# A change to a kernel

A Trainium2 kernel in Tile for eight cores. Each change is traced through the code before it is run; then its result is given, and at the end why.

## The inputs

From the reference program:

~~~python
kernel_name = 'mk_seq_postln_d1_jaxref_r8_86fc22'
~~~

The reference program's inputs, by name, type and shape, before any split over the cores:

~~~text
L0_attn_x: bfloat16 [16, 256, 128]
L0_attn_wq: bfloat16 [128, 128]
L0_attn_bq: bfloat16 [128]
L0_attn_wk: bfloat16 [128, 128]
L0_attn_bk: bfloat16 [128]
L0_attn_wv: bfloat16 [128, 128]
L0_attn_bv: bfloat16 [128]
L0_attn_wo: bfloat16 [128, 128]
L0_attn_bo: bfloat16 [128]
L0_ffn_Wg: bfloat16 [128, 8]
L0_ffn_W1: bfloat16 [8, 128, 256]
L0_ffn_b1: bfloat16 [8, 256]
L0_ffn_W2: bfloat16 [8, 256, 128]
L0_ffn_b2: bfloat16 [8, 128]
~~~

## The kernel

This version passes the check below.

~~~python
import math
from contextlib import ExitStack
import ml_dtypes
import numpy as np
from concourse import bass, mybir
F32 = mybir.dt.float32
BF16 = mybir.dt.bfloat16
I32 = mybir.dt.int32
ACT = mybir.ActivationFunctionType
ALU = mybir.AluOpType
AX = mybir.AxisListType
PSUM = bass.MemoryType.PSUM
D, H, HD, S, E, HID = 128, 16, 8, 256, 8, 256
SCALE = 1.0 / math.sqrt(HD)
LIMIT = 1e25
def input_shard_spec():
    return {"L0_attn_x": (("core_a", "core_b", "hbm"), None, None)}
def _constants():
    p = np.arange(128)
    ident = np.eye(128)
    f = (p % HD) // 2
    inv = 1.0 / 10000.0 ** (2.0 * f / HD)
    ang = inv[:, None] * np.arange(S)[None, :]
    cos = np.cos(ang)
    sin = np.sin(ang) * np.where(p % 2 == 0, -1.0, 1.0)[:, None]
    hm = (((p % 32) // HD)[:, None] == np.arange(4)[None, :]).astype(np.float64)
    return np.concatenate([ident, cos, sin, hm], axis=1).astype(ml_dtypes.bfloat16)
def kernel(tc, ins, outs):
    nc = tc.nc
    x, out = ins["L0_attn_x"], outs[0]
    consts = nc.inline_tensor(_constants(), name="attn_consts")
    with ExitStack() as es:
        cp = es.enter_context(tc.tile_pool(name="const", bufs=1))
        wp = es.enter_context(tc.tile_pool(name="work", bufs=2))
        pp = es.enter_context(tc.tile_pool(name="probs", bufs=4))
        hp_ = es.enter_context(tc.tile_pool(name="hid", bufs=4))
        sc_ps = es.enter_context(tc.tile_pool(name="sc_ps", bufs=2, space=PSUM))
        av_ps = es.enter_context(tc.tile_pool(name="av_ps", bufs=1, space=PSUM))
        m_ps = es.enter_context(tc.tile_pool(name="m_ps", bufs=1, space=PSUM))
        h_ps = es.enter_context(tc.tile_pool(name="h_ps", bufs=2, space=PSUM))
        nc.scalar.preload_act_table_set("natural_log_exp_and_others")
        def row(ap):
            return ap.rearrange("(o d) -> o d", o=1)
        x_sb = cp.tile([128, 2, 2, D], BF16, name="x_sb")
        nc.sync.dma_start(out=x_sb[:, 0], in_=x[0].rearrange("(p t) d -> p t d", t=2))
        cst = cp.tile([128, 128 + 512 + 4], BF16, name="cst")
        nc.scalar.dma_start(out=cst[:, 0:128], in_=consts[:, 0:128])
        wqk = cp.tile([128, 2, 2, D], BF16, name="wqk")
        nc.sync.dma_start(out=wqk[:, 1, 0, :], in_=ins["L0_attn_wk"][:, :])
        nc.scalar.dma_start(out=wqk[:, 0, 0, :], in_=ins["L0_attn_wq"][:, :])
        nc.sync.dma_start(out=cst[:, 128:], in_=consts[:, 128:])
        nc.scalar.dma_start(out=x_sb[:, 1], in_=x[1].rearrange("(p t) d -> p t d", t=2))
        brow = cp.tile([128, 2, 2, D], BF16, name="brow")
        nc.vector.memset(brow[:], 0.0)
        nc.gpsimd.dma_start(out=brow[0:1, 1, 0, :], in_=row(ins["L0_attn_bk"]))
        nc.gpsimd.dma_start(out=brow[0:1, 0, 0, :], in_=row(ins["L0_attn_bq"]))
        e0 = cp.tile([128, 256], BF16, name="e0")
        nc.vector.memset(e0[:], 0.0)
        nc.vector.memset(e0[0:1, :], 1.0)
        rows = cp.tile([128, 2 * D + E * D], BF16, name="rows")
        nc.vector.memset(rows[:], 0.0)
        wv = cp.tile([128, D], BF16, name="wv")
        nc.sync.dma_start(out=wv[:], in_=ins["L0_attn_wv"][:, :])
        nc.gpsimd.dma_start(out=rows[0:1, 0:D], in_=row(ins["L0_attn_bv"]))
        nc.gpsimd.dma_start(out=rows[0:1, D : 2 * D], in_=row(ins["L0_attn_bo"]))
        nc.gpsimd.dma_start(
            out=rows[0:1, 2 * D :], in_=ins["L0_ffn_b2"].rearrange("(o e) d -> o (e d)", o=1)
        )
        wo = cp.tile([128, D], BF16, name="wo")
        nc.sync.dma_start(out=wo[:], in_=ins["L0_attn_wo"][:, :])
        w1 = cp.tile([128, E, HID], BF16, name="w1")
        w1r = cp.tile([128, E, HID], BF16, name="w1r")
        wg = cp.tile([128, E], BF16, name="wg")
        wgr = cp.tile([128, E], BF16, name="wgr")
        nc.vector.memset(wg[:], 0.0)
        W1, Wg = ins["L0_ffn_W1"], ins["L0_ffn_Wg"]
        nc.sync.dma_start(out=w1[0:127], in_=W1[:, 1:128, :].rearrange("e d h -> d e h"))
        nc.sync.dma_start(out=w1[127:128], in_=ins["L0_ffn_b1"].rearrange("(o e) h -> o e h", o=1))
        nc.sync.dma_start(
            out=w1r[0:127], in_=W1[:, 0:1, :].rearrange("e d h -> d e h").to_broadcast([127, E, HID])
        )
        nc.sync.dma_start(out=wg[0:127], in_=Wg[1:128, :])
        nc.sync.dma_start(out=wgr[0:127], in_=Wg[0:1, :].to_broadcast([127, E]))
        w2 = cp.tile([128, E, 2, D], BF16, name="w2")
        nc.sync.dma_start(out=w2[:], in_=ins["L0_ffn_W2"].rearrange("e (p c) d -> p e c d", c=2))
        eps = cp.tile([128, 1], F32, name="eps")
        nc.vector.memset(eps[:], 1e-5)
        ones = cp.tile([128, 1], BF16, name="ones")
        nc.vector.memset(ones[:], 1.0)
        ident = cst[:, 0:128]
        rope = cst[:, 128:640].rearrange("p (t s) -> p t s", t=2)
        hmask = cst[:, 640:644]
        hm32 = cp.tile([128, 4], F32, name="hm32")
        nc.vector.tensor_copy(hm32[:], hmask)
        v_aug = cp.tile([128, 4, H, HD + 1], BF16, name="v_aug")
        nc.gpsimd.memset(v_aug[:], 1.0)
        for src in (wqk, brow):
            v = src[:].rearrange("p n t (m two) -> p n t m two", two=2)
            for a in range(2):
                nc.vector.tensor_copy(v[:, :, 1, :, a], v[:, :, 0, :, 1 - a])
        x1 = [cp.tile([128, 2, D + 1], BF16, name=f"x1_{b}") for b in range(2)]
        x1T = [cp.tile([128, 2, 128], BF16, name=f"x1T{b}") for b in range(2)]
        gate = [cp.tile([128, 2, E], F32, name=f"gate{b}") for b in range(2)]
        for b in range(2):
            nc.vector.memset(x1[b][:, :, D : D + 1], 1.0)
        yout = [cp.tile([128, 2, D], BF16, name=f"yout{b}") for b in range(2)]
        stat = cp.tile([128, 4], F32, name="stat")
        xT = [cp.tile([128, S], BF16, name=f"xT{b}") for b in range(2)]
        qrot, kmask = [None, None], [None, None]
        def project(b):
            xt_ps = m_ps.tile([128, 2, 128], BF16, name=f"xt_ps{b}", tag="m")
            for t in range(2):
                nc.tensor.transpose(xt_ps[:, t, :], x_sb[:, b, t, :], ident)
            xv = xT[b][:].rearrange("d (p t) -> d t p", t=2)
            nc.scalar.copy(xv, xt_ps[:])
            rot = [None, None]
            for n in (1, 0):
                ps = h_ps.tile([128, 2, S], F32, name=f"qk_ps{b}{n}", tag="h")
                for w in range(2):
                    nc.tensor.matmul(ps[:, w, :], lhsT=wqk[:, n, w, :], rhs=xT[b][:], start=(w == 0), stop=False)
                for w in range(2):
                    nc.tensor.matmul(ps[:, w, :], lhsT=brow[:, n, w, :], rhs=e0[:], start=False, stop=(w == 1))
                t2 = wp.tile([128, 2, S], BF16, name=f"t2_{b}{n}", tag="t2")
                nc.vector.tensor_tensor(t2[:], ps[:], rope, op=ALU.mult)
                r = cp.tile([128, S], BF16, name=f"rot{b}{n}")
                nc.vector.tensor_tensor(r[:], t2[:, 0, :], t2[:, 1, :], op=ALU.add)
                rot[n] = r
                if n == 1:
                    km = cp.tile([128, 4, S], BF16, name=f"kmask{b}")
                    for j in range(4):
                        eng = nc.vector if b == 1 or j < 2 else nc.gpsimd
                        eng.tensor_scalar(km[:, j, :], r[:], hm32[:, j : j + 1], None, op0=ALU.mult)
            qrot[b], kmask[b] = rot[0], km
            vps = m_ps.tile([128, 2, D], F32, name=f"v_ps{b}", tag="m")
            for t in range(2):
                nc.tensor.matmul(
                    vps[:, t, :], lhsT=xT[b][:, 128 * t : 128 * t + 128], rhs=wv[:], start=(t == 0), stop=False
                )
                nc.tensor.matmul(vps[:, t, :], lhsT=e0[:, 0:128], rhs=rows[:, 0:D], start=False, stop=(t == 1))
            nc.scalar.copy(
                v_aug[:, 2 * b : 2 * b + 2, :, 0:HD], vps[:].rearrange("p t (h d) -> p t h d", d=HD)
            )
        def attention(b, nm="", negmax=None):
            av = av_ps.tile([128, 2, H, HD + 1], F32, name=f"av{nm}{b}", tag="av")
            for j in range(4):
                for half in range(2):
                    sc = sc_ps.tile([128, 2, 512], F32, name=f"sc{nm}{b}{j}{half}", tag="sc")
                    for u in range(2):
                        i = 2 * half + u
                        rs = slice(32 * i, 32 * i + 32)
                        h = 4 * i + j
                        for kt in range(2):
                            dst = sc[:, u, 256 * kt : 256 * kt + 256 - 128 * kt]
                            nc.tensor.matmul(
                                dst,
                                lhsT=kmask[b][rs, j, 128 * kt : 128 * kt + 128],
                                rhs=qrot[b][rs, 128 * kt : 256],
                                start=True,
                                stop=negmax is None,
                            )
                            if negmax is not None:
                                nc.tensor.matmul(
                                    dst,
                                    lhsT=ident[0:16, h : h + 1].to_broadcast([16, 128]),
                                    rhs=negmax[:, 128 * kt : 256],
                                    start=False,
                                    stop=True,
                                )
                    pr = pp.tile([128, 2, 384], BF16, name=f"pr{nm}{b}{j}{half}", tag="pr")
                    nc.scalar.activation(pr[:], sc[:, :, 0:384], ACT.Exp, scale=SCALE)
                    diag = pr[:].rearrange("p u (k q) -> p u k q", q=128)[:, :, 0:3:2, :]
                    nc.gpsimd.affine_select(
                        diag, diag, [[0, 2], [0, 2], [1, 128]], ALU.is_ge, 0.0, base=0, channel_multiplier=-1
                    )
                    for u in range(2):
                        h = 4 * (2 * half + u) + j
                        for t in range(2):
                            nc.tensor.matmul(
                                av[0:64, t, h, :], lhsT=pr[:, u, t:128:2], rhs=v_aug[:, 2 * b, h, :],
                                start=True, stop=True,
                            )
                            nc.tensor.matmul(
                                av[64:128, t, h, :], lhsT=pr[:, u, 128 + t : 256 : 2], rhs=v_aug[:, 2 * b, h, :],
                                start=True, stop=False,
                            )
                            nc.tensor.matmul(
                                av[64:128, t, h, :], lhsT=pr[:, u, 256 + t : 384 : 2], rhs=v_aug[:, 2 * b + 1, h, :],
                                start=False, stop=True,
                            )
            return av
        def layernorm(src_of, dst_of, nm):
            st = wp.tile([128, 2, 6], F32, name=f"st{nm}", tag="st")
            mv = wp.tile([128, 2, 2], F32, name=f"mv{nm}", tag="mv")
            for t in range(2):
                nc.vector.bn_stats(st[:, t, :], src_of(t))
            for t in range(2):
                nc.vector.bn_aggr(mv[:, t, :], st[:, t, :])
            rs = wp.tile([128, 2], F32, name=f"rs{nm}", tag="rs")
            nc.scalar.activation(rs[:], mv[:, :, 1], ACT.Ln, bias=eps[:])
            nc.scalar.activation(rs[:], rs[:], ACT.Exp, scale=-0.5)
            for t in range(2):
                nc.vector.tensor_scalar(
                    dst_of(t), src_of(t), mv[:, t, 0:1], rs[:, t : t + 1], op0=ALU.subtract, op1=ALU.mult
                )
        def finish_attention(b, av, nm=""):
            rec = wp.tile([128, 2, H], F32, name=f"rec{nm}{b}", tag="rec")
            nc.vector.reciprocal(rec[:], av[:, :, :, HD])
            att = wp.tile([128, 2, H, HD], BF16, name=f"att{nm}{b}", tag="att")
            nc.vector.tensor_tensor(
                att[:], av[:, :, :, 0:HD], rec[:].unsqueeze(3).to_broadcast([128, 2, H, HD]), op=ALU.mult
            )
            if not nm:
                nc.vector.reduce_max(stat[:, 2 * b : 2 * b + 1], av[:, :, :, HD], axis=AX.XY)
                nc.vector.reduce_max(stat[:, 2 * b + 1 : 2 * b + 2], rec[:], axis=AX.XY)
            at_ps = m_ps.tile([128, 2, 128], BF16, name=f"at_ps{nm}{b}", tag="m")
            for t in range(2):
                nc.tensor.transpose(at_ps[:, t, :], att[:, t].rearrange("p h d -> p (h d)"), ident)
            aT = wp.tile([128, 2, 128], BF16, name=f"aT{nm}{b}", tag="aT")
            nc.vector.tensor_copy(aT[:], at_ps[:])
            z_ps = m_ps.tile([128, 2, D], F32, name=f"z_ps{nm}{b}", tag="m")
            for t in range(2):
                nc.tensor.matmul(z_ps[:, t, :], lhsT=ident, rhs=x_sb[:, b, t, :], start=(t == 0), stop=False)
                nc.tensor.matmul(z_ps[:, t, :], lhsT=e0[:, 0:128], rhs=rows[:, D : 2 * D], start=False, stop=False)
            for t in range(2):
                nc.tensor.matmul(z_ps[:, t, :], lhsT=aT[:, t, :], rhs=wo[:], start=False, stop=(t == 1))
            layernorm(lambda t: z_ps[:, t, :], lambda t: x1[b][:, t, 0:D], f"a{nm}{b}")
            x1_ps = m_ps.tile([128, 2, 128], BF16, name=f"x1_ps{nm}{b}", tag="m")
            for t in range(2):
                nc.tensor.transpose(x1_ps[:, t, :], x1[b][:, t, 1 : D + 1], ident)
            nc.vector.tensor_copy(x1T[b][:], x1_ps[:])
            lg_ps = m_ps.tile([128, 2, E], F32, name=f"lg_ps{nm}{b}", tag="m")
            for t in range(2):
                nc.tensor.matmul(lg_ps[:, t, :], lhsT=x1T[b][:, t, :], rhs=wg[:], start=(t == 0), stop=(t == 1))
            m8 = wp.tile([128, 2, 8], F32, name=f"m8{nm}{b}", tag="m8")
            for t in range(2):
                nc.vector.max(m8[:, t, :], lg_ps[:, t, :])
            d8 = wp.tile([128, 2, E], F32, name=f"d8{nm}{b}", tag="d8")
            nc.vector.tensor_tensor(d8[:], lg_ps[:], m8[:, :, 0:1].to_broadcast([128, 2, E]), op=ALU.subtract)
            mk = wp.tile([128, 2, E], F32, name=f"mk{nm}{b}", tag="mk")
            nc.vector.tensor_tensor(mk[:], lg_ps[:], m8[:, :, 1:2].to_broadcast([128, 2, E]), op=ALU.is_ge)
            nc.scalar.activation(d8[:], d8[:], ACT.Exp)
            s = gate[b]
            nc.vector.tensor_tensor(s[:], d8[:], mk[:], op=ALU.mult)
            ss = wp.tile([128, 2], F32, name=f"ss{nm}{b}", tag="ss")
            nc.vector.reduce_sum(ss[:], s[:], axis=AX.X)
            nc.vector.reciprocal(ss[:], ss[:])
            nc.vector.tensor_tensor(s[:], s[:], ss[:].unsqueeze(2).to_broadcast([128, 2, E]), op=ALU.mult)
        def experts(b, big, nm=""):
            n = 2 if big else 1
            xt = x1T[b][:].rearrange("p t s -> p (t s)")
            prod = wp.tile([128, 2, E, D], BF16, name=f"prod{nm}{b}", tag="prod")
            for g in range(2):
                yp = []
                for t in range(2):
                    if big:
                        y = h_ps.tile([128, 4, D], F32, name=f"y{nm}{b}{g}{t}", tag="h")
                    else:
                        y = h_ps.tile([128, 4, D], F32, name=f"y{nm}{b}{g}{t}", tag="h")
                    nc.tensor.matmul(
                        y[:].rearrange("p e d -> p (e d)"), lhsT=e0[:, 0:128],
                        rhs=rows[:, 2 * D + 512 * g : 2 * D + 512 * g + 512], start=True, stop=False,
                    )
                    yp.append(y)
                for ee in range(0, 4, n):
                    pool, tag = (sc_ps, "sc") if big else (m_ps, "m")
                    hp = pool.tile([128, n, 2, S], F32, name=f"h{nm}{b}{g}{ee}", tag=tag)
                    hs = hp_.tile([128, n, 2, S], BF16, name=f"hs{nm}{b}{g}{ee}", tag="hs")
                    for k in range(n):
                        e = 4 * g + ee + k
                        for c in range(2):
                            nc.tensor.matmul(
                                hp[:, k, c, :], lhsT=w1[:, e, c::2], rhs=xt, start=(c == 0), stop=(c == 1)
                            )
                    if big:
                        nc.scalar.activation(hs[:], hp[:], ACT.Relu)
                    else:
                        nc.vector.tensor_scalar(hs[:], hp[:], 0.0, None, op0=ALU.max)
                    for k in range(n):
                        e = 4 * g + ee + k
                        for t in range(2):
                            for c in range(2):
                                nc.tensor.matmul(
                                    yp[t][:, ee + k, :], lhsT=hs[:, k, c, 128 * t : 128 * t + 128],
                                    rhs=w2[:, e, c, :], start=False, stop=(ee + k == 3 and c == 1),
                                )
                for t in range(2):
                    nc.vector.tensor_tensor(
                        prod[:, t, 4 * g : 4 * g + 4, :], yp[t][:],
                        gate[b][:, t, 4 * g : 4 * g + 4].unsqueeze(2).to_broadcast([128, 4, D]), op=ALU.mult,
                    )
            acc = m_ps.tile([128, 2, D], F32, name=f"acc{nm}{b}", tag="m")
            for t in range(2):
                nc.tensor.matmul(acc[:, t, :], lhsT=ident, rhs=x1[b][:, t, 0:D], start=(t == 0), stop=False)
            for t in range(2):
                for e in range(E):
                    nc.tensor.matmul(
                        acc[:, t, :], lhsT=ident, rhs=prod[:, t, e, :], start=False, stop=(t == 1 and e == E - 1)
                    )
            layernorm(lambda t: acc[:, t, :], lambda t: yout[b][:, t, :], f"b{nm}{b}")
        def negated_row_max(b):
            neg = wp.tile([128, 128], BF16, name=f"neg{b}", tag="neg")
            nc.gpsimd.memset(neg[:], 0.0)
            nc.gpsimd.affine_select(
                neg[:], neg[:], [[-1, 128]], ALU.is_ge, -1e30, base=0, channel_multiplier=1
            )
            mx = wp.tile([128, 2, H], F32, name=f"mx{b}", tag="mx")
            for i in range(4):
                rs = slice(32 * i, 32 * i + 32)
                for j in range(4):
                    for qt in range(2):
                        sc = m_ps.tile([128, 256], F32, name=f"mxs{b}{i}{j}{qt}", tag="m")
                        n = 128 * (qt + 1)
                        nc.tensor.matmul(
                            sc[:, 0:n], lhsT=qrot[b][rs, 128 * qt : 128 * qt + 128], rhs=kmask[b][rs, j, 0:n],
                            start=True, stop=False,
                        )
                        nc.tensor.matmul(sc[:, n - 128 : n], lhsT=ident, rhs=neg[:], start=False, stop=True)
                        nc.vector.reduce_max(mx[:, qt, 4 * i + j : 4 * i + j + 1], sc[:, 0:n], axis=AX.X)
            nm = wp.tile([128, 2, H], BF16, name=f"nm{b}", tag="nm")
            nc.vector.tensor_scalar(nm[:], mx[:], -1.0, None, op0=ALU.mult)
            nmT_ps = m_ps.tile([16, 2, 128], BF16, name=f"nmT_ps{b}", tag="m")
            for qt in range(2):
                nc.tensor.transpose(nmT_ps[:, qt, :], nm[:, qt, :], ident)
            nmT = wp.tile([16, 256], BF16, name=f"nmT{b}", tag="nmT")
            nc.vector.tensor_copy(nmT[:], nmT_ps[:].rearrange("h q s -> h (q s)"))
            return nmT
        project(0)
        project(1)
        nc.vector.tensor_tensor(wg[0:127], wg[0:127], wgr[0:127], op=ALU.subtract)
        nc.vector.tensor_tensor(w1[0:127], w1[0:127], w1r[0:127], op=ALU.subtract)
        av0 = attention(0)
        av1 = attention(1)
        finish_attention(0, av0)
        finish_attention(1, av1)
        good = cp.tile([128, 4], BF16, name="good")
        nc.vector.tensor_scalar(good[:], stat[:], LIMIT, None, op0=ALU.is_le)
        n_ps = m_ps.tile([1, 4], F32, name="n_ps", tag="m")
        nc.tensor.matmul(n_ps[:], lhsT=ones[:], rhs=good[:], start=True, stop=True)
        cnt = cp.tile([1, 1], I32, name="cnt")
        with nc.allow_low_precision("exact small integers"):
            nc.vector.reduce_sum(cnt[:], n_ps[:], axis=AX.X)
        flag = nc.values_load(cnt[0:1, 0:1], min_val=0, max_val=512)
        experts(0, False)
        with tc.If(flag < 512, preferred_fallthrough_block=False):
            for b in range(2):
                av = attention(b, "s", negated_row_max(b)[:])
                finish_attention(b, av, "s")
                if b == 0:
                    experts(0, False, "s")
        experts(1, True)
        for b in range(2):
            every = cp.tile([128, 8, 2, D], BF16, name=f"every{b}")
            with tc.collective(replica_groups=[list(range(8))], shared_outs=[every[:]], sems=1) as cc:
                (recv,) = cc.sems
                inc = cc.remote_dma_broadcast_einops(
                    every[:], yout[b][:], remote_sem=recv, repeat="R p t f -> S p R t f"
                )
                cc.wait_inc(recv, inc, acquire=[every[:]])
            nc.sync.dma_start(
                out=out.rearrange("(r b) (p t) d -> b p r t d", b=2, t=2)[b], in_=every[:]
            )
~~~

## The check

Each version is built for the chip and then run in the instruction-level simulator with its race detector on. The run must end, and the outputs must be finite and agree with the reference within bounds. A version can fail by a data race, a semaphore race, a deadlock, NaN or inf, wrong values, a read of memory that it has not written, or a refusal by the build. The simulator fills memory that was never written with NaN and refuses most reads of bytes that still belong to an earlier tile. Tile gives a tile its slot at its first write; tiles of one tag take their slots in the order in which the code first writes them, while other ready work may be reordered; a deadlock over slots is found when the kernel is built.

## Change 1, to the kernel above

~~~diff
--- before.py
+++ after.py
@@ -24,7 +24,7 @@
     cos = np.cos(ang)
     sin = np.sin(ang) * np.where(p % 2 == 0, -1.0, 1.0)[:, None]
     hm = (((p % 32) // HD)[:, None] == np.arange(4)[None, :]).astype(np.float64)
-    return np.concatenate([ident, cos, sin, hm], axis=1).astype(ml_dtypes.bfloat16)
+    return np.concatenate([cos, sin, hm, ident], axis=1).astype(ml_dtypes.bfloat16)
 def kernel(tc, ins, outs):
     nc = tc.nc
     x, out = ins["L0_attn_x"], outs[0]
@@ -32,40 +32,42 @@
     with ExitStack() as es:
         cp = es.enter_context(tc.tile_pool(name="const", bufs=1))
         wp = es.enter_context(tc.tile_pool(name="work", bufs=2))
-        pp = es.enter_context(tc.tile_pool(name="probs", bufs=4))
-        hp_ = es.enter_context(tc.tile_pool(name="hid", bufs=4))
-        sc_ps = es.enter_context(tc.tile_pool(name="sc_ps", bufs=2, space=PSUM))
+        hid = es.enter_context(tc.tile_pool(name="hid", bufs=4))
+        sc_ps = es.enter_context(tc.tile_pool(name="sc_ps", bufs=1, space=PSUM))
         av_ps = es.enter_context(tc.tile_pool(name="av_ps", bufs=1, space=PSUM))
         m_ps = es.enter_context(tc.tile_pool(name="m_ps", bufs=1, space=PSUM))
         h_ps = es.enter_context(tc.tile_pool(name="h_ps", bufs=2, space=PSUM))
+        y_ps = es.enter_context(tc.tile_pool(name="y_ps", bufs=1, space=PSUM))
         nc.scalar.preload_act_table_set("natural_log_exp_and_others")
         def row(ap):
             return ap.rearrange("(o d) -> o d", o=1)
         x_sb = cp.tile([128, 2, 2, D], BF16, name="x_sb")
-        nc.sync.dma_start(out=x_sb[:, 0], in_=x[0].rearrange("(p t) d -> p t d", t=2))
-        cst = cp.tile([128, 128 + 512 + 4], BF16, name="cst")
-        nc.scalar.dma_start(out=cst[:, 0:128], in_=consts[:, 0:128])
+        cst = cp.tile([128, 644], BF16, name="cst")
         wqk = cp.tile([128, 2, 2, D], BF16, name="wqk")
-        nc.sync.dma_start(out=wqk[:, 1, 0, :], in_=ins["L0_attn_wk"][:, :])
-        nc.scalar.dma_start(out=wqk[:, 0, 0, :], in_=ins["L0_attn_wq"][:, :])
-        nc.sync.dma_start(out=cst[:, 128:], in_=consts[:, 128:])
-        nc.scalar.dma_start(out=x_sb[:, 1], in_=x[1].rearrange("(p t) d -> p t d", t=2))
         brow = cp.tile([128, 2, 2, D], BF16, name="brow")
         nc.vector.memset(brow[:], 0.0)
+        nc.sync.dma_start(out=x_sb[:, 0], in_=x[0].rearrange("(p t) d -> p t d", t=2))
+        nc.scalar.dma_start(out=wqk[:, 1, 0, :], in_=ins["L0_attn_wk"][:, :])
         nc.gpsimd.dma_start(out=brow[0:1, 1, 0, :], in_=row(ins["L0_attn_bk"]))
+        nc.sync.dma_start(out=wqk[:, 0, 0, :], in_=ins["L0_attn_wq"][:, :])
         nc.gpsimd.dma_start(out=brow[0:1, 0, 0, :], in_=row(ins["L0_attn_bq"]))
+        nc.sync.dma_start(out=cst[:, 0:516], in_=consts[:, 0:516])
+        nc.sync.dma_start(out=x_sb[:, 1], in_=x[1].rearrange("(p t) d -> p t d", t=2))
+        ident_t = cp.tile([128, 128], BF16, name="ident")
+        ident = ident_t[:]
+        nc.vector.memset(ident, 1.0)
+        nc.gpsimd.affine_select(ident, ident, [[-1, 128]], ALU.is_equal, 0.0, base=0, channel_multiplier=1)
         e0 = cp.tile([128, 256], BF16, name="e0")
         nc.vector.memset(e0[:], 0.0)
         nc.vector.memset(e0[0:1, :], 1.0)
-        rows = cp.tile([128, 2 * D + E * D], BF16, name="rows")
+        rows = cp.tile([128, 2 * D], BF16, name="rows")
         nc.vector.memset(rows[:], 0.0)
+        b2 = cp.tile([128, D], BF16, name="b2")
+        nc.vector.memset(b2[:], 0.0)
         wv = cp.tile([128, D], BF16, name="wv")
         nc.sync.dma_start(out=wv[:], in_=ins["L0_attn_wv"][:, :])
         nc.gpsimd.dma_start(out=rows[0:1, 0:D], in_=row(ins["L0_attn_bv"]))
         nc.gpsimd.dma_start(out=rows[0:1, D : 2 * D], in_=row(ins["L0_attn_bo"]))
-        nc.gpsimd.dma_start(
-            out=rows[0:1, 2 * D :], in_=ins["L0_ffn_b2"].rearrange("(o e) d -> o (e d)", o=1)
-        )
         wo = cp.tile([128, D], BF16, name="wo")
         nc.sync.dma_start(out=wo[:], in_=ins["L0_attn_wo"][:, :])
         w1 = cp.tile([128, E, HID], BF16, name="w1")
@@ -83,21 +85,27 @@
         nc.sync.dma_start(out=wgr[0:127], in_=Wg[0:1, :].to_broadcast([127, E]))
         w2 = cp.tile([128, E, 2, D], BF16, name="w2")
         nc.sync.dma_start(out=w2[:], in_=ins["L0_ffn_W2"].rearrange("e (p c) d -> p e c d", c=2))
+        nc.sync.dma_start(out=b2[0:E, :], in_=ins["L0_ffn_b2"][:, :])
         eps = cp.tile([128, 1], F32, name="eps")
         nc.vector.memset(eps[:], 1e-5)
         ones = cp.tile([128, 1], BF16, name="ones")
         nc.vector.memset(ones[:], 1.0)
-        ident = cst[:, 0:128]
-        rope = cst[:, 128:640].rearrange("p (t s) -> p t s", t=2)
-        hmask = cst[:, 640:644]
+        rope = cst[:, 0:512].rearrange("p (t s) -> p t s", t=2)
+        hmask = cst[:, 512:516]
         hm32 = cp.tile([128, 4], F32, name="hm32")
-        nc.vector.tensor_copy(hm32[:], hmask)
         v_aug = cp.tile([128, 4, H, HD + 1], BF16, name="v_aug")
         nc.gpsimd.memset(v_aug[:], 1.0)
-        for src in (wqk, brow):
-            v = src[:].rearrange("p n t (m two) -> p n t m two", two=2)
+        probs = [cp.tile([128, 2, 512], BF16, name=f"probs{i}") for i in range(4)]
+        for t in probs:
+            nc.gpsimd.memset(t[:, :, 0:128], 0.0)
+        gpad = [cp.tile([128, 2, 128], BF16, name=f"gpad{b}") for b in range(2)]
+        for t in gpad:
+            nc.gpsimd.memset(t[:], 0.0)
+        for src, n in ((brow, 1), (wqk, 1), (brow, 0), (wqk, 0)):
+            v = src[:, n].rearrange("p t (m two) -> p t m two", two=2)
             for a in range(2):
-                nc.vector.tensor_copy(v[:, :, 1, :, a], v[:, :, 0, :, 1 - a])
+                nc.vector.tensor_copy(v[:, 1, :, a], v[:, 0, :, 1 - a])
+        nc.vector.tensor_copy(hm32[:], hmask)
         x1 = [cp.tile([128, 2, D + 1], BF16, name=f"x1_{b}") for b in range(2)]
         x1T = [cp.tile([128, 2, 128], BF16, name=f"x1T{b}") for b in range(2)]
         gate = [cp.tile([128, 2, E], F32, name=f"gate{b}") for b in range(2)]
@@ -107,12 +115,11 @@
         stat = cp.tile([128, 4], F32, name="stat")
         xT = [cp.tile([128, S], BF16, name=f"xT{b}") for b in range(2)]
         qrot, kmask = [None, None], [None, None]
-        def project(b):
+        def project_qk(b):
             xt_ps = m_ps.tile([128, 2, 128], BF16, name=f"xt_ps{b}", tag="m")
             for t in range(2):
                 nc.tensor.transpose(xt_ps[:, t, :], x_sb[:, b, t, :], ident)
-            xv = xT[b][:].rearrange("d (p t) -> d t p", t=2)
-            nc.scalar.copy(xv, xt_ps[:])
+            nc.scalar.copy(xT[b][:].rearrange("d (p t) -> d t p", t=2), xt_ps[:])
             rot = [None, None]
             for n in (1, 0):
                 ps = h_ps.tile([128, 2, S], F32, name=f"qk_ps{b}{n}", tag="h")
@@ -127,10 +134,11 @@
                 rot[n] = r
                 if n == 1:
                     km = cp.tile([128, 4, S], BF16, name=f"kmask{b}")
-                    for j in range(4):
-                        eng = nc.vector if b == 1 or j < 2 else nc.gpsimd
-                        eng.tensor_scalar(km[:, j, :], r[:], hm32[:, j : j + 1], None, op0=ALU.mult)
+                    nc.vector.tensor_scalar(km[:, 0, :], r[:], hm32[:, 0:1], None, op0=ALU.mult)
             qrot[b], kmask[b] = rot[0], km
+            for j in range(1, 4):
+                nc.vector.tensor_scalar(km[:, j, :], rot[1][:], hm32[:, j : j + 1], None, op0=ALU.mult)
+        def project_v(b):
             vps = m_ps.tile([128, 2, D], F32, name=f"v_ps{b}", tag="m")
             for t in range(2):
                 nc.tensor.matmul(
@@ -140,54 +148,51 @@
             nc.scalar.copy(
                 v_aug[:, 2 * b : 2 * b + 2, :, 0:HD], vps[:].rearrange("p t (h d) -> p t h d", d=HD)
             )
-        def attention(b, nm="", negmax=None):
-            av = av_ps.tile([128, 2, H, HD + 1], F32, name=f"av{nm}{b}", tag="av")
+        turn = [0]
+        def attention(b, av, sc, nm="", negmax=None):
             for j in range(4):
                 for half in range(2):
-                    sc = sc_ps.tile([128, 2, 512], F32, name=f"sc{nm}{b}{j}{half}", tag="sc")
+                    par = turn[0] % 2
+                    pr = probs[turn[0] % 4]
+                    turn[0] += 1
                     for u in range(2):
                         i = 2 * half + u
                         rs = slice(32 * i, 32 * i + 32)
                         h = 4 * i + j
-                        for kt in range(2):
-                            dst = sc[:, u, 256 * kt : 256 * kt + 256 - 128 * kt]
+                        c0 = 768 * par + 384 * u
+                        parts = [(c0, 1, 128, 256), (c0 + 128, 0, 0, 256)]
+                        if par == 1 and u == 0:
+                            parts = [parts[0], (c0 + 128, 0, 0, 128), (c0 + 256, 0, 128, 256)]
+                        for c, kt, q0, q1 in parts:
+                            dst = sc[:, c : c + q1 - q0]
                             nc.tensor.matmul(
-                                dst,
-                                lhsT=kmask[b][rs, j, 128 * kt : 128 * kt + 128],
-                                rhs=qrot[b][rs, 128 * kt : 256],
-                                start=True,
-                                stop=negmax is None,
+                                dst, lhsT=kmask[b][rs, j, 128 * kt : 128 * kt + 128], rhs=qrot[b][rs, q0:q1],
+                                start=True, stop=negmax is None,
                             )
                             if negmax is not None:
                                 nc.tensor.matmul(
-                                    dst,
-                                    lhsT=ident[0:16, h : h + 1].to_broadcast([16, 128]),
-                                    rhs=negmax[:, 128 * kt : 256],
-                                    start=False,
-                                    stop=True,
+                                    dst, lhsT=ident[0:16, h : h + 1].to_broadcast([16, 128]), rhs=negmax[:, q0:q1],
+                                    start=False, stop=True,
                                 )
-                    pr = pp.tile([128, 2, 384], BF16, name=f"pr{nm}{b}{j}{half}", tag="pr")
-                    nc.scalar.activation(pr[:], sc[:, :, 0:384], ACT.Exp, scale=SCALE)
-                    diag = pr[:].rearrange("p u (k q) -> p u k q", q=128)[:, :, 0:3:2, :]
+                    nc.scalar.activation(
+                        pr[:, :, 128:512],
+                        sc[:, 768 * par : 768 * par + 768].rearrange("p (u c) -> p u c", u=2),
+                        ACT.Exp, scale=SCALE,
+                    )
+                    diag = pr[:, :, 128:384].rearrange("p u (k q) -> p u k q", q=128)
                     nc.gpsimd.affine_select(
                         diag, diag, [[0, 2], [0, 2], [1, 128]], ALU.is_ge, 0.0, base=0, channel_multiplier=-1
                     )
                     for u in range(2):
                         h = 4 * (2 * half + u) + j
                         for t in range(2):
-                            nc.tensor.matmul(
-                                av[0:64, t, h, :], lhsT=pr[:, u, t:128:2], rhs=v_aug[:, 2 * b, h, :],
-                                start=True, stop=True,
-                            )
-                            nc.tensor.matmul(
-                                av[64:128, t, h, :], lhsT=pr[:, u, 128 + t : 256 : 2], rhs=v_aug[:, 2 * b, h, :],
-                                start=True, stop=False,
-                            )
-                            nc.tensor.matmul(
-                                av[64:128, t, h, :], lhsT=pr[:, u, 256 + t : 384 : 2], rhs=v_aug[:, 2 * b + 1, h, :],
-                                start=False, stop=True,
-                            )
-            return av
+                            for kt in range(2):
+                                c0 = 256 * (1 - kt) + t
+                                nc.tensor.matmul(
+                                    av[:, t, h, :], lhsT=pr[:, u, c0 : c0 + 255 : 2], rhs=v_aug[:, 2 * b + kt, h, :],
+                                    start=(kt == 0), stop=(kt == 1),
+                                )
+                    yield
         def layernorm(src_of, dst_of, nm):
             st = wp.tile([128, 2, 6], F32, name=f"st{nm}", tag="st")
             mv = wp.tile([128, 2, 2], F32, name=f"mv{nm}", tag="mv")
@@ -245,57 +250,50 @@
             nc.vector.reduce_sum(ss[:], s[:], axis=AX.X)
             nc.vector.reciprocal(ss[:], ss[:])
             nc.vector.tensor_tensor(s[:], s[:], ss[:].unsqueeze(2).to_broadcast([128, 2, E]), op=ALU.mult)
-        def experts(b, big, nm=""):
-            n = 2 if big else 1
+            nc.vector.tensor_copy(gpad[b][:, :, 0:E], s[:])
+        def experts(b, hidden, relu, nm=""):
             xt = x1T[b][:].rearrange("p t s -> p (t s)")
-            prod = wp.tile([128, 2, E, D], BF16, name=f"prod{nm}{b}", tag="prod")
-            for g in range(2):
-                yp = []
-                for t in range(2):
-                    if big:
-                        y = h_ps.tile([128, 4, D], F32, name=f"y{nm}{b}{g}{t}", tag="h")
+            prod = wp.tile([128, E, 2, D], BF16, name=f"prod{nm}{b}", tag="prod")
+            for g in range(4):
+                y = y_ps.tile([128, 2, 2, D], F32, name=f"y{nm}{b}{g}", tag="y")
+                hs = []
+                for k in range(2):
+                    e = 2 * g + k
+                    hp = hidden(e)
+                    h = hid.tile([128, 2, S], BF16, name=f"hs{nm}{b}{e}", tag="hs")
+                    for c in range(2):
+                        nc.tensor.matmul(hp[:, c, :], lhsT=w1[:, e, c::2], rhs=xt, start=(c == 0), stop=(c == 1))
+                    if relu(e) is nc.scalar:
+                        nc.scalar.activation(h[:], hp[:], ACT.Relu)
                     else:
-                        y = h_ps.tile([128, 4, D], F32, name=f"y{nm}{b}{g}{t}", tag="h")
-                    nc.tensor.matmul(
-                        y[:].rearrange("p e d -> p (e d)"), lhsT=e0[:, 0:128],
-                        rhs=rows[:, 2 * D + 512 * g : 2 * D + 512 * g + 512], start=True, stop=False,
-                    )
-                    yp.append(y)
-                for ee in range(0, 4, n):
-                    pool, tag = (sc_ps, "sc") if big else (m_ps, "m")
-                    hp = pool.tile([128, n, 2, S], F32, name=f"h{nm}{b}{g}{ee}", tag=tag)
-                    hs = hp_.tile([128, n, 2, S], BF16, name=f"hs{nm}{b}{g}{ee}", tag="hs")
-                    for k in range(n):
-                        e = 4 * g + ee + k
+                        nc.vector.tensor_scalar(h[:], hp[:], 0.0, None, op0=ALU.max)
+                    hs.append(h)
+                for k in range(2):
+                    for t in range(2):
                         for c in range(2):
                             nc.tensor.matmul(
-                                hp[:, k, c, :], lhsT=w1[:, e, c::2], rhs=xt, start=(c == 0), stop=(c == 1)
+                                y[:, k, t, :], lhsT=hs[k][:, c, 128 * t : 128 * t + 128], rhs=w2[:, 2 * g + k, c, :],
+                                start=(k == 0 and t == 0 and c == 0), stop=(k == 1 and t == 1 and c == 1),
                             )
-                    if big:
-                        nc.scalar.activation(hs[:], hp[:], ACT.Relu)
-                    else:
-                        nc.vector.tensor_scalar(hs[:], hp[:], 0.0, None, op0=ALU.max)
-                    for k in range(n):
-                        e = 4 * g + ee + k
-                        for t in range(2):
-                            for c in range(2):
-                                nc.tensor.matmul(
-                                    yp[t][:, ee + k, :], lhsT=hs[:, k, c, 128 * t : 128 * t + 128],
-                                    rhs=w2[:, e, c, :], start=False, stop=(ee + k == 3 and c == 1),
-                                )
-                for t in range(2):
-                    nc.vector.tensor_tensor(
-                        prod[:, t, 4 * g : 4 * g + 4, :], yp[t][:],
-                        gate[b][:, t, 4 * g : 4 * g + 4].unsqueeze(2).to_broadcast([128, 4, D]), op=ALU.mult,
-                    )
+                nc.vector.tensor_tensor(
+                    prod[:, 2 * g : 2 * g + 2], y[:],
+                    gate[b][:, :, 2 * g : 2 * g + 2].rearrange("p t e -> p e t").unsqueeze(3).to_broadcast([128, 2, 2, D]),
+                    op=ALU.mult,
+                )
+            gT_ps = m_ps.tile([128, 2, 128], BF16, name=f"gT_ps{nm}{b}", tag="m")
+            for t in range(2):
+                nc.tensor.transpose(gT_ps[:, t, :], gpad[b][:, t, :], ident)
+            gT = wp.tile([128, 2, 128], BF16, name=f"gT{nm}{b}", tag="gT")
+            nc.vector.tensor_copy(gT[:], gT_ps[:])
             acc = m_ps.tile([128, 2, D], F32, name=f"acc{nm}{b}", tag="m")
             for t in range(2):
                 nc.tensor.matmul(acc[:, t, :], lhsT=ident, rhs=x1[b][:, t, 0:D], start=(t == 0), stop=False)
-            for t in range(2):
-                for e in range(E):
-                    nc.tensor.matmul(
-                        acc[:, t, :], lhsT=ident, rhs=prod[:, t, e, :], start=False, stop=(t == 1 and e == E - 1)
-                    )
+                nc.tensor.matmul(acc[:, t, :], lhsT=gT[:, t, :], rhs=b2[:], start=False, stop=False)
+            for e in range(E):
+                nc.tensor.matmul(
+                    acc[:].rearrange("p t d -> p (t d)"), lhsT=ident, rhs=prod[:, e].rearrange("p t d -> p (t d)"),
+                    start=False, stop=(e == E - 1),
+                )
             layernorm(lambda t: acc[:, t, :], lambda t: yout[b][:, t, :], f"b{nm}{b}")
         def negated_row_max(b):
             neg = wp.tile([128, 128], BF16, name=f"neg{b}", tag="neg")
@@ -324,38 +322,70 @@
             nmT = wp.tile([16, 256], BF16, name=f"nmT{b}", tag="nmT")
             nc.vector.tensor_copy(nmT[:], nmT_ps[:].rearrange("h q s -> h (q s)"))
             return nmT
-        project(0)
-        project(1)
+        def av_tile(b, nm=""):
+            return av_ps.tile([128, 2, H, HD + 1], F32, name=f"av{nm}{b}", tag="av")
+        def small_hidden(b, nm=""):
+            return lambda e: h_ps.tile([128, 2, S], F32, name=f"h{nm}{b}{e}", tag="h")
+        every = [cp.tile([128, 8, 2, D], BF16, name=f"every{b}") for b in range(2)]
+        def gather(dst, src):
+            with tc.collective(replica_groups=[list(range(8))], shared_outs=[dst], sems=1) as cc:
+                (recv,) = cc.sems
+                pat = "R p t f -> S p R t f" if len(src.shape) == 3 else "R p f -> S p R f"
+                inc = cc.remote_dma_broadcast_einops(dst, src, remote_sem=recv, repeat=pat)
+                cc.wait_inc(recv, inc, acquire=[dst])
+        def deliver(b):
+            gather(every[b][:], yout[b][:])
+            nc.sync.dma_start(
+                out=out.rearrange("(r b) (p t) d -> b p r t d", b=2, t=2)[b], in_=every[b][:]
+            )
+        def new_scores(nm):
+            return sc_ps.tile([128, 1536], F32, name=f"sc{nm}", tag="sc")
+        project_qk(0)
+        sc = new_scores("")
+        av0 = av_tile(0)
+        a0 = attention(0, av0, sc)
+        project_v(0)
+        next(a0)
+        next(a0)
+        project_qk(1)
+        project_v(1)
+        for _ in a0:
+            pass
         nc.vector.tensor_tensor(wg[0:127], wg[0:127], wgr[0:127], op=ALU.subtract)
         nc.vector.tensor_tensor(w1[0:127], w1[0:127], w1r[0:127], op=ALU.subtract)
-        av0 = attention(0)
-        av1 = attention(1)
         finish_attention(0, av0)
+        av1 = av_tile(1)
+        for _ in attention(1, av1, sc):
+            pass
         finish_attention(1, av1)
+        experts(0, small_hidden(0), lambda e: nc.vector)
+        deliver(0)
+        sc2 = new_scores("2")
+        experts(
+            1,
+            lambda e: sc2[:, 512 * (e % 3) : 512 * (e % 3) + 512].rearrange("p (c s) -> p c s", c=2),
+            lambda e: nc.scalar,
+        )
         good = cp.tile([128, 4], BF16, name="good")
         nc.vector.tensor_scalar(good[:], stat[:], LIMIT, None, op0=ALU.is_le)
         n_ps = m_ps.tile([1, 4], F32, name="n_ps", tag="m")
         nc.tensor.matmul(n_ps[:], lhsT=ones[:], rhs=good[:], start=True, stop=True)
-        cnt = cp.tile([1, 1], I32, name="cnt")
+        cnt = cp.tile([1, 1], F32, name="cnt")
+        nc.vector.reduce_sum(cnt[:], n_ps[:], axis=AX.X)
+        cnts = cp.tile([1, 8, 1], F32, name="cnts")
+        gather(cnts[:], cnt[:])
+        total = cp.tile([1, 1], I32, name="total")
         with nc.allow_low_precision("exact small integers"):
-            nc.vector.reduce_sum(cnt[:], n_ps[:], axis=AX.X)
-        flag = nc.values_load(cnt[0:1, 0:1], min_val=0, max_val=512)
-        experts(0, False)
-        with tc.If(flag < 512, preferred_fallthrough_block=False):
+            nc.vector.reduce_sum(total[:], cnts[:], axis=AX.XY)
+        deliver(1)
+        flag = nc.values_load(total[0:1, 0:1], min_val=0, max_val=4096)
+        with tc.If(flag < 4096):
+            scs = new_scores("s")
             for b in range(2):
-                av = attention(b, "s", negated_row_max(b)[:])
+                nmx = negated_row_max(b)
+                av = av_tile(b, "s")
+                for _ in attention(b, av, scs, "s", nmx[:]):
+                    pass
                 finish_attention(b, av, "s")
-                if b == 0:
-                    experts(0, False, "s")
-        experts(1, True)
-        for b in range(2):
-            every = cp.tile([128, 8, 2, D], BF16, name=f"every{b}")
-            with tc.collective(replica_groups=[list(range(8))], shared_outs=[every[:]], sems=1) as cc:
-                (recv,) = cc.sems
-                inc = cc.remote_dma_broadcast_einops(
-                    every[:], yout[b][:], remote_sem=recv, repeat="R p t f -> S p R t f"
-                )
-                cc.wait_inc(recv, inc, acquire=[every[:]])
-            nc.sync.dma_start(
-                out=out.rearrange("(r b) (p t) d -> b p r t d", b=2, t=2)[b], in_=every[:]
-            )
+                experts(b, small_hidden(b, "s"), lambda e: nc.scalar, "s")
+                deliver(b)
~~~

### Trace

1. The hunks in diff order.
 - Constants: column order becomes cos, sin, hm, ident.
 - Pools: `pp` goes, `hid` stays at 4, `sc_ps` drops to one buffer, `y_ps` is new.
 - Loads: they are reordered, `cst[:, 0:516]` is one DMA, `ident` is built on chip, `rows` shrinks, `b2` is new.
 - `probs`, `gpad` and the pairwise swap of `wqk`/`brow` are new or reworked.
 - `project` splits into `project_qk` and `project_v`.
 - `attention` becomes a generator over a packed `[128, 1536]` score tile and full-height AV matmuls.
 - `finish_attention` fills `gpad`.
 - `experts` uses `y` in pairs and adds b2 through the gate.
 - The tail gathers a count over eight cores, delivers early, and repeats both batches inside the `If`.

2. Constants: does each slice meet its new column? cos is 0–255, sin 256–511, hm 512–515. `rope = cst[:, 0:512]` and `hmask = cst[:, 512:516]` match. Columns 516–643 of `cst` are unwritten and have no reader. `ident` is set to 1.0, then `affine_select` keeps p − f = 0 and fills 0.0, which is the identity.

3. Do the PSUM banks fit? The score tile is 1536 × 4 = 6144 bytes, 3 banks. `av` is 2·16·9·4 = 1152 bytes, 1 bank. `m` takes 1, `h` takes 2 and `y` (2·2·128·4 = 2048 bytes) takes 1. The sum is 8 of 8.

4. Swaps and kmask. `v[:, 1, :, a]` takes `v[:, 0, :, 1 - a]` for each of the four (source, n) pairs, so all of `wqk` and `brow` is filled before `project_qk(0)`. `km[:, 0]` is written in the loop and `km[:, 1..3]` from `rot[1]` after it, so all four planes have a writer. `project_v(0)` is traced before the first `next(a0)`, so `v_aug[:, 0:2]` has its values before AV.

5. Probability columns: does the padded layout give each query its keys? Columns 0–127 are zero, 128–255 hold kt=1 for q 128–255, and 256–511 hold kt=0 for q 0–255. The diagonal blocks are 128–383, which `diag` covers. For kt=0, t=0 the slice is `256:511:2`, 128 columns; for t=1 it is `257:512:2`. For kt=1, t=0 it is `0:255:2`: zeros for early queries, then the kt=1 block. Partition m is query 2m+t, as `x_sb` is laid out. Each pair of matmuls opens with `start` and closes before the next head opens, so clearing the bank's bits harms no open sum.

6. Score columns by hand.
 - First trip, par=0, half=0. u=0 (rows 0–31): c=0..127 and 128..383, bank 0. u=1 (rows 32–63): c0=384, 384..511 in bank 0, then 512..767 in bank 1.
 - Second trip, par=1, half=1. u=0 (rows 64–95): 768..895 and 896..1023 in bank 1, then 1024..1151 in bank 2. u=1 (rows 96–127): 1152..1279 and 1280..1535 in bank 2.
 - The last trip of a batch, turn 7, has par=1 and repeats the second pattern.
 No matmul crosses a bank, and the split for `par == 1 and u == 0` serves exactly that.

7. Who else writes bank 0 at that moment? The operands are `kmask[b][rs, ...]` and `qrot[b][rs, ...]` with `rs = slice(32 * i, 32 * i + 32)`, so K is 32 and the row tile follows the start partition. The last matmul of u=0 (row tile 0) writes bank 0 columns 128–383; the very next, u=1 (row tile 32), writes bank 0 columns 384–511. Both have M=128, so both touch all four quadrants. The old tile gave each u its own bank through `sc[:, u, ...]` of `[128, 2, 512]`; that separation is gone.

8. Is there an ordering between those two? The Trainium skill's TensorE page says matmuls of different row groups run concurrently in the array, with starts about 4 ns apart. Its PSUM page says different row tiles may not access one bank at the same time, that software must prevent it, and that two such writes into one bank and quadrant raise a collision or give wrong sums. Disjoint columns do not help. Tile gives two TensorE instructions in one tensor only queue order, which does not cover different row tiles. No printed line places a wait between u=0 and u=1: both feed one `activation` afterwards. The suspicion stands. It recurs in bank 2 for par=1 at columns 1024–1151 against 1152–1279.

9. Could ScalarE reads collide too? `exp` for par=0 reads banks 0 and 1 while par=1 writes bank 1. That is one tensor and two engines, and Tile serializes a same-bank pair, so this one is ordered.

10. Experts. `y` starts only at k=0, t=0, c=0, clearing the bank; later regions find clear bits, overwrite, then accumulate. The gate view `p e t` matches `[k, t]`. `sc2` hands out whole banks by `e % 3`, and the reuse at e=3 waits for the Relu of e=0. `b2` rows 0–7 are loaded and the rest are zero; `gpad` columns 8–127 are zero; `gT.T @ b2` is the gated bias. `gT_ps` is copied out before `acc` takes the `m` slot.

11. Slots of one tag. `sc`, `sc2` and `scs` follow one another after their last readers. `av0` is read by `finish_attention(0, av0)` before `av1` is first written. No circular hold appears.

12. Tail. Every good core counts 128·4 = 512, eight give 4096, exact in F32, and the I32 sum is under `allow_low_precision`. All cores compute the same total, so the collectives inside the `If` would be entered by all or none. `cnts` is `[1, 8, 1]`, matching `R p f -> S p R f`. How the builder treats a collective within an `If` is not printed.

13. Weighing. Arithmetic, layouts and slots close. What remains is the adjacent pair of row tiles sharing bank 0 in the first score group, present on every schedule because both sit consecutively on TensorE with no wait. The likely failure is a PSUM bank conflict; the remaining chance of passing rests on the checker not modelling overlap of row tiles.

Verdict before the run: it fails with a data race (chance of passing: 30 in 100).

### Result

The version failed with a data race.

~~~text
concourse.bass_interp.WorkerRaceCondition: Worker process crashed during simulation: 1 (exit code 1), 2 (exit code 1), 3 (exit code 1), 4 (exit code 1), 5 (exit code 1), 6 (exit code 1), 7 (exit code 1), 8 (exit code 1)
Worker 1 raised bass_rust.PsumBankConflict: PSUM bank conflict (core 0): PE WRITE(sc_230) and the earlier PE WRITE(sc_230) both use PSUM bank 0, partitions 0-31, and nothing orders them: the earlier instruction is PE instruction #36 and engine PE is only synchronized with PE instructions through #28. PSUM collision: two Tensor Engine matmuls from different row tiles (stationary operands at SBUF partitions 0 and 32, tiling mode 32x128) write the same PSUM bank quadrant (partitions 0-127 and 0-127) without ordering. The PE array runs different row tiles of one tiling mode concurrently; on trn2 t [cut]
Prior Instruction I-239 :  PE Matmult out=[dt.float32@sc_230_set+128:[[1536, 128], [1, 256]]] in=[dt.bfloat16@rot00_225_set:[[256, 32], [1, 256]], dt.bfloat16@kmask0_216_set:[[1024, 32], [1, 128]]] start_tensor_calc=True stop_tensor_calc=True tile_size=(32, 128) tile_position=(0, 0) ldweights=False  layer=timed_kernel
Current Instruction I-240 :  PE Matmult out=[dt.float32@sc_230_set+384:[[1536, 128], [1, 128]]] in=[dt.bfloat16@rot00_225_set+8320:[[256, 32], [1, 128]], dt.bfloat16@kmask0_216_set+32896:[[1024, 32], [1, 128]]] start_tensor_calc=True stop_tensor_calc=True tile_size=(32, 128) tile_position=(32, 0) ldweights=False  layer=timed_kernel
Prior Instruction Traceback:
File "kernel.py", line 348, in kernel
next(a0)
File "kernel.py", line 168, in attention
nc.tensor.matmul(
Fil
~~~

## Trying a fix

Steps 7 and 8 found it: I-239 writes columns 128–383 from row tile 0, I-240 columns 384–511 from row tile 32, both in bank 0, unordered. Step 8's bank 2 pair matches. In the slow arm the negmax matmul, K=16 at partition 0, repeats the slip against row tiles 32–96.

~~~diff
--- before.py
+++ after.py
@@ -153,5 +153,6 @@
             for j in range(4):
                 for half in range(2):
-                    par = turn[0] % 2
+                    m = turn[0] % 3
+                    banks = (m // 2, (m + 3) // 2)
                     pr = probs[turn[0] % 4]
                     turn[0] += 1
@@ -160,8 +161,6 @@
                         rs = slice(32 * i, 32 * i + 32)
                         h = 4 * i + j
-                        c0 = 768 * par + 384 * u
+                        c0 = 512 * banks[u]
                         parts = [(c0, 1, 128, 256), (c0 + 128, 0, 0, 256)]
-                        if par == 1 and u == 0:
-                            parts = [parts[0], (c0 + 128, 0, 0, 128), (c0 + 256, 0, 128, 256)]
                         for c, kt, q0, q1 in parts:
                             dst = sc[:, c : c + q1 - q0]
@@ -172,10 +171,12 @@
                             if negmax is not None:
                                 nc.tensor.matmul(
-                                    dst, lhsT=ident[0:16, h : h + 1].to_broadcast([16, 128]), rhs=negmax[:, q0:q1],
+                                    dst, lhsT=ident[:, h : h + 1].to_broadcast([128, 128]), rhs=negmax[:, q0:q1],
                                     start=False, stop=True,
                                 )
                     nc.scalar.activation(
                         pr[:, :, 128:512],
-                        sc[:, 768 * par : 768 * par + 768].rearrange("p (u c) -> p u c", u=2),
+                        sc[:].rearrange("p (k c) -> p k c", c=512)[
+                            :, banks[0] : banks[1] + 1 : banks[1] - banks[0], 0:384
+                        ],
                         ACT.Exp, scale=SCALE,
                     )
@@ -320,6 +321,7 @@
             for qt in range(2):
                 nc.tensor.transpose(nmT_ps[:, qt, :], nm[:, qt, :], ident)
-            nmT = wp.tile([16, 256], BF16, name=f"nmT{b}", tag="nmT")
-            nc.vector.tensor_copy(nmT[:], nmT_ps[:].rearrange("h q s -> h (q s)"))
+            nmT = wp.tile([128, 256], BF16, name=f"nmT{b}", tag="nmT")
+            nc.vector.memset(nmT[:], 0.0)
+            nc.vector.tensor_copy(nmT[0:16], nmT_ps[:].rearrange("h q s -> h (q s)"))
             return nmT
         def av_tile(b, nm=""):
~~~

The two heads of a trip now use bank pairs (0,1), (0,2), (1,2) in rotation. A bank's next writer overlaps what the previous exp read, so it waits for that exp and thereby for the older matmuls. The tile stays at 3 banks and the total at 8. The zero-padded negmax uses all 128 rows. The remaining risk is a fault in the tail collectives, which the early stop could have hidden. Chance of passing: 77 in 100.

The patched version passed the check.

The passing run bears out that one bank per head closes the reported conflict, though no chip ran the patched version. The patch cures the fault and keeps the 1536-column tile in 3 banks. It gives up the contiguous 768-column packing: each bank leaves 128 columns idle during scores, and consecutive trips still share a bank. The zero-padded `negmax` hunk was not tested alone, and a pass does not show that the `If` arm executed.

## Why change 1 failed

Different row tiles of one tiling mode may not write one bank and quadrant at the same time. Queue order does not prevent it, so software must: this is the rule of the Trainium skill's PSUM page. Before the change, `sc[:, u, ...]` on a `[128, 2, 512]` tile gave each `u` its own 2 KiB bank.

A chip would report it too: the skill measured error 1004 for such writes at four or more columns.

The trace in hindsight. Step 7 decided it, with the bank arithmetic of step 6 and the rule of step 8.

The first result settles the doubt of step 13: the checker does model row tiles that overlap. Step 12 left open how the builder treats a collective inside the `If`. The first result's message was raised during simulation, so the build had accepted it, and the patched version then passed, which still does not show that the arm executed.

The trace did not look at the `ident[0:16, ...]` accumulation in the guarded path. It puts row tile 0 onto the bank that rows `32 * i` have just written, a conflict by the same rule for `i` above 0. The kernel before the change has the same pair, so change 1 did not bring it in.

To carry over. When a change packs matmul outputs tighter in PSUM, compute bank, quadrants and row tile (start partition of the stationary operand) for each pair of matmuls that nothing but the queue orders. Two different row tiles of one tiling mode in one bank and quadrant need an ordering that queue order does not give, even with disjoint columns.
